# A change to a kernel

A Trainium2 kernel in raw Bass. Each change is traced through the code before it is run; then its result is given, and at the end why.

## The kernel

This version passes the check below. Parts that the changes do not touch are left out, as marked.

~~~python
from contextlib import ExitStack
import concourse.bass as bass
from concourse import mybir
F32 = mybir.dt.float32
F32R = mybir.dt.float32r
BF16 = mybir.dt.bfloat16
ALU = mybir.AluOpType
ACT = mybir.ActivationFunctionType
AX = mybir.AxisListType
ds = bass.ds
P = 128
HI, LO = 0, 1
PARTS = ((HI, HI), (LO, HI), (HI, LO))
# ... lines 14 to 16 left out
def run_steps(eng, step, total, period, first, ahead):
    loops = (total - first - ahead) // period
    for k in range(first):
        step(0, k)
    with eng.Fori(0, loops) as it:
        for k in range(first, first + period):
            step(it, k)
    for k in range(first, total - loops * period):
        step(loops, k)
def first_then_loop(eng, step, total):
    step(0)
    with eng.Fori(1, total) as i:
# ... lines 29 to 31 left out
def sandwich_kernel(nc, x_d, qkv1_d, wo1_d, qkvo2_d, ln_w_d, gate_d, moe_d, stack_d, out_d):
    B, TB, D = x_d.shape
# ... lines 34 to 40 stand in the diff
    E = gate_d.shape[2]
    EI = 176
    MG, _, MGC, _ = moe_d.shape
    TOPK = 4
    SCALE1 = float(DH1) ** -0.5
    SCALE2 = 192.0 ** -0.5
    WQKV2 = 3 * C * P
    QOFF = [0]
    for kj in range(TPB):
        QOFF.append(QOFF[-1] + TB - P * kj)
    POFF = [P * qi * (qi + 1) // 2 for qi in range(TPB + 1)]
    CAUSAL = QOFF[TPB]
    ctx = ExitStack()
    with ctx:
        def sb(stack, name, shape, dt=F32):
            return stack.enter_context(nc.sbuf_tensor(name, shape, dt))
        def sem(name):
            return ctx.enter_context(nc.semaphore(name))
        bank = [ctx.enter_context(nc.psum_tensor(f"bank{i}", [P, 512], F32)) for i in range(8)]
# ... lines 60 to 62 left out
        xT = sb(ctx, "xT", [P, 2, C, B * TB], F32R)
        ident = sb(ctx, "ident", [P, P])
        ident_b = sb(ctx, "ident_b", [P, P], BF16)
        mask_f = sb(ctx, "mask_f", [P, P])
        mask_b = sb(ctx, "mask_b", [P, P], BF16)
        ln_w = sb(ctx, "ln_w", [P, 2, C])
# ... lines 69 to 76 stand in the diff
        v1 = hs[:, :, :].rearrange("p t d -> p (t d)").rearrange("p (g k n) -> p g k n", g=G1, k=TPB)
        oT1 = acc[:, :, :].rearrange("p c t -> p (c t)").rearrange("p (g t) -> p g t", g=G1)
        q1_hl = xT[:, :, :, :].rearrange("p a c t -> p (a c t)").rearrange("p (g a t) -> p g a t", g=G1, a=2)
        with ExitStack() as l1:
            k1_hl = sb(l1, "k1_hl", [P, G1, 2, TB], F32R)
            v1_pad = sb(l1, "v1_pad", [P, TPB, GH, P])
            p1 = sb(l1, "p1", [P, 2, CAUSAL])
            pT1 = sb(l1, "pT1", [P, CAUSAL])
            stk = sb(l1, "stk", [P, 2, 2, TB], F32R)
            sel_raw = sb(l1, "sel_raw", [P, 16 * P])
# ... lines 87 to 102 stand in the diff
            stat2 = sb(l2, "stat2", [P, 3, 2, TPB])
        with ExitStack() as l3:
            xn2 = sb(l3, "xn2", [P, T, D])
            moe_hl = sb(l3, "moe_hl", [P, MGC, 2, 3 * C * P], F32R)
            sel_c = sb(l3, "sel_c", [64, MGC, P], F32R)
            sel_f = sb(l3, "sel_f", [64, MG, MGC, P])
# ... lines 109 to 116 left out
        x_in = [sem(f"x_in{b}") for b in range(B)]
        w1_in = sem("w1_in"); wo1_in = sem("wo1_in"); sel_in = sem("sel_in"); small_in = sem("small_in")
# ... lines 119 to 126 left out
        a1_exp = sem("a1_exp"); a1_rcp = sem("a1_rcp"); a1_norm = sem("a1_norm"); a1_t = sem("a1_t")
        a1_pta = sem("a1_pta"); a1_ptd = sem("a1_ptd"); a1_pv = sem("a1_pv"); a1_vpad = sem("a1_vpad")
        a1_zero = sem("a1_zero"); a1_o = sem("a1_o")
        m_y = sem("m_y"); m_ys = sem("m_ys"); m_u = sem("m_u"); m_nrm = sem("m_nrm"); m_x1 = sem("m_x1")
        m_hs = sem("m_hs"); m_xn = sem("m_xn"); m_tp = sem("m_tp"); m_hi = sem("m_hi"); m_lo = sem("m_lo")
        b_rawqkv = sem("b_rawqkv"); b_rawo = sem("b_rawo"); b_wqkv = sem("b_wqkv"); b_wo = sem("b_wo")
        b_qkv = sem("b_qkv"); b_hi = sem("b_hi"); b_lo = sem("b_lo"); b_s = sem("b_s"); b_max = sem("b_max")
        b_exp = sem("b_exp"); b_rcp = sem("b_rcp"); b_norm = sem("b_norm"); b_t = sem("b_t")
        b_pth = sem("b_pth"); b_ptl = sem("b_ptl"); b_pv = sem("b_pv"); b_oh = sem("b_oh"); b_ol = sem("b_ol")
        b_e = sem("b_e"); b_acc = sem("b_acc")
        r_tp = sem("r_tp"); r_hid = sem("r_hid"); r_xn = sem("r_xn"); r_tp2 = sem("r_tp2"); r_hi = sem("r_hi")
        r_lo = sem("r_lo"); r_lg = sem("r_lg"); r_sub = sem("r_sub"); r_exp = sem("r_exp"); r_w = sem("r_w")
        r_tp3 = sem("r_tp3"); r_wh = sem("r_wh"); r_wl = sem("r_wl"); r_gate = sem("r_gate")
        r_sel = sem("r_sel"); r_zero = sem("r_zero")
        e_raw = sem("e_raw"); e_split = sem("e_split"); e_g = sem("e_g"); e_w = sem("e_w"); e_u = sem("e_u")
        e_silu = sem("e_silu"); e_sw = sem("e_sw"); e_h = sem("e_h"); e_hh = sem("e_hh"); e_hlo = sem("e_hlo")
# ... lines 143 to 153 stand in the diff
                pool.sem_inc(pool_met, 1)
        def f32(ap):
            return ap.bitcast(F32)
# ... lines 157 to 162 stand in the diff
        u_out = xn2
        @block.sync
        def _(sp):
# ... lines 166 to 188 stand in the diff
                sp.wait_ge(e_split, g * MGC)
                sp.dma_start(raw_moe[:, :, :], moe_d[ds(g, 1)].rearrange("a p c n -> p (a c) n"))\
                    .then_inc(e_raw, 16)
            for b in range(B):
                sp.wait_ge(f_out, b + 1)
                sp.dma_start(out_d[b].rearrange("(j p) d -> p j d", p=P),
                             u_out[:, TPB * b:TPB * (b + 1), :]).then_inc(stored, 16)
            sp.wait_ge(stored, 16 * B)
        @block.gpsimd
        def _(pool):
# ... lines 199 to 216 left out
            def step1(it, k):
# ... lines 218 to 220 left out
                if not isinstance(n, int) or (n >= 2 and n + GH - 2 < N1):
                    pool_wait(pool, a1_pv, (n - 1) * TPB)
# ... lines 223 to 226 left out
            pool.memset(acc[:, :, :], 0.0).then_inc(b_acc0, 1)
            meet(pool, 2)
            def split2(raw, hl, count, done):
                pool.tensor_copy(hl[:, HI, :], raw[:, :]).then_inc(b_half, 1)
                pool_wait(pool, b_half, count)
                pool.tensor_tensor(hl[:, LO, :], raw[:, :], f32(hl[:, HI, :]), ALU.subtract).then_inc(done, 1)
            pool_wait(pool, b_rawqkv, 16)
            split2(raw_qkv, w2_hl, 1, b_wqkv)
# ... lines 235 to 255 stand in the diff
            pool.wait_ge(r_sel, 1)
            cnt = 1
            for half in range(2):
                part = sel_f[32 * half:32 * half + 32, :, :, :].rearrange("p g c n -> p (g c n)")
                width = MG * MGC * P
                for base, sign in ((0, 1), (EI - 1, -1)):
                    pool.affine_select(out=part, in_=part, compare_op=ALU.is_ge, fill=0.0, base=base,
                                       pattern=[[sign, width]], channel_multiplier=-sign * EI).then_inc(r_sel, 1)
# ... lines 264 to 277 stand in the diff
                n = it * PER3 + k
                static = isinstance(n, int)
                if not static or n < NE:
                    pool_wait(pool, e_hh, n + 1)
                    pool.tensor_tensor(h_hl[:, k % 2, LO, :], h_t[:, k % 2, :], f32(h_hl[:, k % 2, HI, :]),
                                       ALU.subtract).then_inc(e_hlo, 1)
                m = k - 2
                if 0 <= m < PER3 and m // MGC == B - 1 and (not static or it + 1 < MG):
# ... lines 286 to 292 stand in the diff
            roots = [0]
            def take_root():
# ... lines 295 to 299 left out
            act.activation(sel[:, :], sel_raw[:, :], ACT.Copy).then_inc(sel_ok, 1)
            act.wait_ge(gate_in, 16)
            act.activation(gate_hl[:, HI, :, :], gate_raw[:, :, :], ACT.Copy).then_inc(gate_ok, 1)
            def project(b):
                for c in range(C):
# ... lines 305 to 307 left out
                    act.activation(xT1[:, c, :], bank[c][:, :], ACT.Copy).then_inc(ph1_xT, 1)
# ... lines 309 to 313 left out
                for i in range(2):
                    act.wait_ge(ph1_mm, b * 6 + (5 + i))
                    for c in range(C):
                        ins = act.activation(
                            v1[:, b * 2 + c, 2 * i:2 * i + 2, :],
                            bank[6 + i][:, :].rearrange("p (j c n) -> p c j n", j=2, c=C)[:, c], ACT.Copy)
                    ins.then_inc(ph1_v, 1)
            first_then_loop(act, project, B)
            meet(act, 0)
# ... lines 323 to 329 stand in the diff
                if static and n == 0:
                    take_stack(0, 0)
                def exp(t):
                    qi = TPB - 1 - t
# ... lines 334 to 340 stand in the diff
                    kj = TPB - 1 - t
# ... lines 342 to 348 stand in the diff
                    exp(0)
                    exp(1)
                if values:
                    take_pt(1)
                if softmax:
# ... lines 354 to 357 left out
                if k % 2 == 0 and (not static or n // 2 + 1 < N1 // 2):
                    if not static or n >= 2:
                        act.wait_ge(a1_s, n * TPB)
# ... lines 361 to 371 left out
            for b in range(B):
                for c in range(C):
                    act.wait_ge(m_tp, b * C + c + 1)
                    act.activation(xT[:, HI, c, TB * b:TB * (b + 1)], bank[b * C + c][:, :], ACT.Copy,
# ... lines 376 to 424 stand in the diff
                    act.wait_ge(r_tp2, b * C + c + 1)
                    act.activation(xT[:, HI, c, TB * b:TB * (b + 1)], bank[b * C + c][:, :], ACT.Copy,
                                   scale=ln_w[:, 1, c:c + 1]).then_inc(r_hi, 1)
            act.wait_ge(r_sub, 1)
            act.activation(pr[:, :, :], lg[:, :, :], ACT.Exp).then_inc(r_exp, 1)
            act.wait_ge(r_zero, 1)
            for b in range(B):
# ... lines 432 to 440 stand in the diff
                act.activation(h_s[:, k % 2, :], bank[k % 2][:, :], ACT.Silu).then_inc(e_silu, 1)
                act.wait_ge(e_h, n + 1)
# ... lines 443 to 449 stand in the diff
            links = [0]
            def link(*instructions):
                for ins in instructions:
                    ins.then_inc(chain, 1)
# ... lines 454 to 486 left out
            def project(b):
                if later(b):
                    dve.wait_ge(ph1_tp, b * C)
                for j in range(TPB):
                    dve.tensor_scalar(xn1[:, j, :], x_sb[:, b * TPB + j, :], sm[:, 0, ds(b * TPB + j, 1)],
                                      sm[:, 1, ds(b * TPB + j, 1)], ALU.subtract, ALU.mult).then_inc(ph1_xn, 1)
                for m in range(4):
                    dst, scale = (q1_hl, SCALE1) if m < 2 else (k1_hl, 1.0)
# ... lines 495 to 500 left out
            def step1(it, k):
                n = it * GH + k
                static = isinstance(n, int)
# ... lines 504 to 518 stand in the diff
                    row_max(1)
                if values:
                    take_pt(0)
                if softmax:
# ... lines 523 to 526 left out
                if softmax:
                    dve.wait_ge(a1_exp, n * TPB + TPB)
                    dve.reciprocal(stat1[:, 2, k % 2, :], stat1[:, 1, k % 2, :]).then_inc(a1_rcp, 1)
                    dve.wait_ge(a1_rcp, n + 1)
                    for t in range(TPB):
                        qi = TPB - 1 - t
                        pt = p1[:, k % 2, POFF[qi]:POFF[qi + 1]]
                        dve.tensor_scalar(pt, pt, stat1[:, 2, k % 2, t:t + 1], None, ALU.mult)\
# ... lines 535 to 541 stand in the diff
                dve.wait_ge(m_ys, g + 1)
                link(*[dve.bn_stats(st6[:, i, :], y_sb[:, i, :]) for i in (2 * g, 2 * g + 1)])
            row_stats(LN_EPS)
            link(*[dve.tensor_scalar(u_sb[:, i, :], y_sb[:, i, :], mean[:, i:i + 1], rstd[:, i:i + 1],
                                     ALU.subtract, ALU.mult) for i in range(T)])
# ... lines 547 to 554 left out
            for i in range(T):
                dve.tensor_scalar(y_sb[:, i, :], hs[:, i, :], rstd[:, i:i + 1], None, ALU.mult).then_inc(m_xn, 1)
            dve.wait_ge(small_in, 16)
            for b in range(B):
                for c in range(C):
                    dve.wait_ge(m_hi, b * C + c + 1)
                    cols = slice(TB * b, TB * (b + 1))
                    dve.scalar_tensor_tensor(xT[:, LO, c, cols], bank[b * C + c][:, :], ln_w[:, 0, c:c + 1],
# ... lines 563 to 587 stand in the diff
                            dve.wait_ge(b_acc0, 1)
# ... lines 589 to 610 stand in the diff
                two = hs[:, 2 * g:2 * g + 2, :].rearrange("p j d -> p (j d)")
                dve.tensor_tensor(two, two, bank[g][:, :], ALU.add).then_inc(r_hid, 1)
# ... lines 613 to 615 left out
            for i in range(T):
                dve.tensor_scalar(xn2[:, i, :], hs[:, i, :], rstd[:, i:i + 1], None, ALU.mult).then_inc(r_xn, 1)
            for b in range(B):
                for c in range(C):
                    dve.wait_ge(r_hi, b * C + c + 1)
                    cols = slice(TB * b, TB * (b + 1))
                    dve.scalar_tensor_tensor(xT[:, LO, c, cols], bank[b * C + c][:, :], ln_w[:, 1, c:c + 1],
                                             f32(xT[:, HI, c, cols]), ALU.mult, ALU.subtract).then_inc(r_lo, 1)
# ... lines 624 to 691 left out
        def _(pe):
            def product(out, pairs, start=True, stop=True, **kw):
# ... lines 694 to 701 stand in the diff
            def project(b):
                pe.wait_ge(ph1_xn, b * TPB + TPB)
                if later(b):
                    pe.wait_ge(ph1_xT, b * C)
                for c in range(C):
                    for j in range(TPB):
                        ins = pe.transpose(bank[c][:, P * j:P * (j + 1)], xn1[:, j, P * c:P * (c + 1)], ident[:, :])
                    ins.then_inc(ph1_tp, 1)
# ... lines 710 to 717 left out
                for i in range(2):
                    for j in (0, 1):
                        rows = slice(P * (2 * i + j), P * (2 * i + j + 1))
                        ins = product(bank[6 + i][:, D * j:D * (j + 1)],
                                      [(xT1[:, c, rows], qkv1[:, c, 2 * D:3 * D]) for c in range(C)])
                    ins.then_inc(ph1_mm, 1)
            first_then_loop(pe, project, B)
            pe.wait_ge(sel_ok, 1)
# ... lines 726 to 732 stand in the diff
                n = it * GH + k
                static = isinstance(n, int)
                softmax, values = not static or n < N1, not static or n >= 1
                head, prev = k % GH, (k - 1) % GH
                if static and n == 0:
                    stack(0, 0)
                def scores(t):
                    qi = TPB - 1 - t
# ... lines 741 to 753 stand in the diff
                    if not static or n >= 2 or t >= 2:
# ... lines 755 to 761 stand in the diff
                def values_of(t):
                    kj = TPB - 1 - t
                    pe.wait_ge(a1_pta if t % 2 else a1_ptd, n * 2 + (t // 2 - 1))
                    if t == 0:
# ... lines 766 to 772 stand in the diff
                    scores(0)
                    scores(1)
                if values:
                    turn(0)
# ... lines 777 to 787 stand in the diff
                    values_of(2)
                    values_of(3)
                if k % 2 == 0 and (not static or n // 2 + 1 < N1 // 2):
                    pe.wait_ge(a1_stk, n + 2)
                    stack(it + (k + 2) // GH, (k // 2 + 1) % PAIRS1)
            run_steps(pe, step1, N1 + 1, GH, 2, 5)
            meet(pe, 1)
            pe.wait_ge(wo1_in, 16)
            for g in range(T // 2):
                for r in range(2):
                    b, j = divmod(2 * g + r, TPB)
                    ins = product(bank[g][:, D * r:D * (r + 1)],
                                  [(oT1[:, 2 * b + c, P * j:P * (j + 1)], wo1[:, c, :]) for c in range(C)])
                ins.then_inc(m_y, 1)
            def turn_all(src, ready, done):
                for b in range(B):
                    pe.wait_ge(ready, TPB * (b + 1))
                    for c in range(C):
                        for j in range(TPB):
                            ins = pe.transpose(bank[b * C + c][:, P * j:P * (j + 1)],
                                               src[:, TPB * b + j, P * c:P * (c + 1)], ident[:, :])
                        ins.then_inc(done, 1)
            def turn_acc(done):
                for g in range(T // 2):
                    for r in range(2):
                        for c in range(C):
                            i = 2 * g + r
                            ins = pe.transpose(bank[g][:, D * r + P * c:D * r + P * (c + 1)],
                                               acc[:, c, P * i:P * (i + 1)], ident[:, :])
                    ins.then_inc(done, 1)
            pe.wait_ge(m_ys, T // 2)
# ... lines 819 to 845 stand in the diff
                    kj = TPB - 1 - t
# ... lines 847 to 907 stand in the diff
            turn_all(xn2, r_xn, r_tp2)
            pe.wait_ge(r_lo, B * C)
            pe.wait_ge(gate_lo, 1)
            for i in range(T):
                ins = product(bank[0][:, E * i:E * (i + 1)],
                              [(xT[:, s, c, P * i:P * (i + 1)], gate_hl[:, m, c, :])
                               for c in range(C) for s, m in PARTS])
            ins.then_inc(r_lg, 1)
            pe.wait_ge(r_w, 2)
            for b in range(B):
                for j in range(TPB):
                    ins = pe.transpose(bank[1 + b][0:E + 2, P * j:P * (j + 1)], wtok[:, TPB * b + j, :], ident[:, :])
                ins.then_inc(r_tp3, 1)
# ... lines 921 to 953 left out
def kernel(**inputs):
# ... lines 955 to 958 left out
    D = x.shape[2]
    C = D // P
    def rows(w):
        w = np.asarray(w)
        return w.T.reshape(w.shape[1] // P, P, w.shape[0]).transpose(1, 0, 2)
    qkv1 = np.concatenate([rows(inputs[f"L0_attn_{n}"]) for n in ("Wq", "Wk", "Wv")], axis=2)
    wo1 = rows(inputs["L0_attn_Wo"])
    q_w, kv_w = rows(inputs["L0_ffn_q_w"]), rows(inputs["L0_ffn_kv_w"])
    H2 = 16
    q_w = q_w.reshape(P, C, H2, 192)[..., :P]
# ... lines 969 to 976 stand in the diff
    sh1, sh2 = np.asarray(inputs["L0_ffn_sh_gu_w"]), np.asarray(inputs["L0_ffn_sh_down_w"])
    EI, SI = w1.shape[1] // 2, sh2.shape[1]
    MG, MGC = 5, 5
    pad = np.zeros((MG * MGC * P - w1.shape[0] * EI - SI, D), w1.dtype)
    g_w = rows(np.concatenate([w1[:, :EI].reshape(-1, D), sh1[:SI], pad]))
    u_w = rows(np.concatenate([w1[:, EI:].reshape(-1, D), sh1[SI:], pad]))
# ... lines 983 to 986 left out
    for pair in range(4):
# ... lines 988 to 1002 left out
~~~

## The check

Each version is built for the chip and then run in the instruction-level simulator with its race detector on. The run must end, and the outputs must be finite and agree with the reference within bounds. A version can fail by a data race, a semaphore race, a deadlock, NaN or inf, wrong values, a read of memory that it has not written, or a refusal by the build. The simulator fills memory that was never written with NaN and refuses most reads of bytes that still belong to an earlier tile. The race detector takes semaphore waits and drains, with what follows from them, as order. Queue order serves between TensorE's matmuls and transposes, except in the row-tile case below; on another engine it does not order a compute instruction's write after an earlier compute instruction's read, whatever the distance. It also counts as data races, when nothing orders them, two engines on one PSUM bank and 32-partition quadrant, reads included; two matmuls from different row tiles of one tiling mode into one bank and quadrant; and two Pool instructions in which different Q7 cores both read or both write the same 16 partitions, the cores being counted from each operand's start partition. A wait on an engine's compute instruction covers its earlier compute instructions. Most reads of SBUF or PSUM bytes last written under another tensor's name are refused, padding included.

## Change 1, to the kernel above

~~~diff
--- before.py
+++ after.py
@@ -34,7 +34,7 @@
     C = D // P
     T = B * TB // P
     TPB = TB // P
-    H1, H2 = 16, qkvo2_d.shape[0]
+    H1, H2 = 16, 2 * qkvo2_d.shape[0]
     DH1 = D // H1
     GH = P // DH1
     G1 = B * H1 // GH
@@ -69,8 +69,8 @@
         gate_raw = sb(ctx, "gate_raw", [P, C, E])
         gate_hl = sb(ctx, "gate_hl", [P, 2, C, E], F32R)
         wo1 = sb(ctx, "wo1", [P, C, D])
-        raw_qkv = sb(ctx, "raw_qkv", [P, WQKV2])
-        raw_o = sb(ctx, "raw_o", [P, D])
+        raw_qkv = sb(ctx, "raw_qkv", [P, 2 * WQKV2])
+        raw_o = sb(ctx, "raw_o", [P, 2 * D])
         raw_moe = sb(ctx, "raw_moe", [P, MGC, 3 * C * P])
         st6 = sb(ctx, "st6", [P, T, 6])
         sm = sb(ctx, "sm", [P, 12, T])
@@ -87,16 +87,16 @@
             sel = sb(l1, "sel", [P, 16 * P], F32R)
             xn1 = sb(l1, "xn1", [P, TPB, D])
             xT1 = sb(l1, "xT1", [P, C, TB])
-            qkv1 = sb(l1, "qkv1", [P, C, 3 * D])
+            qkv1 = p1[:, :, :].rearrange("p a n -> p (a n)")[:, 0:C * 3 * D].rearrange("p (c n) -> p c n", c=C)
             stat1 = sb(l1, "stat1", [P, 3, 2, TPB])
         with ExitStack() as l12:
             y_sb = sb(l12, "y_sb", [P, T, D])
             u_sb = sb(l12, "u_sb", [P, T, D])
         with ExitStack() as l2:
-            w2_hl = sb(l2, "w2_hl", [P, 2, WQKV2], F32R)
-            wo2_hl = sb(l2, "wo2_hl", [P, 2, D], F32R)
+            w2_hl = sb(l2, "w2_hl", [P, 2, 2 * WQKV2], F32R)
+            wo2_hl = sb(l2, "wo2_hl", [P, 2, 2 * D], F32R)
             qk2 = sb(l2, "qk2", [P, 2, 2, TB], F32R)
-            v2 = sb(l2, "v2", [P, 2, 2, TB], F32R)
+            v2 = sb(l2, "v2", [P, 2, 2, TPB, 2 * P], F32R)
             p2 = sb(l2, "p2", [P, 2, CAUSAL])
             pT2 = sb(l2, "pT2", [P, 2, CAUSAL], F32R)
             o2 = sb(l2, "o2", [P, 2, TB], F32R)
@@ -143,11 +143,20 @@
         e_dn = sem("e_dn"); e_acc = sem("e_acc")
         f_tp = sem("f_tp"); f_y = sem("f_y"); f_u = sem("f_u"); f_nrm = sem("f_nrm"); f_out = sem("f_out")
         stored = sem("stored")
-        b_half = sem("b_half"); b_acc0 = sem("b_acc0"); e_half = sem("e_half"); gate_ok = sem("gate_ok"); gate_lo = sem("gate_lo"); gate_in = sem("gate_in")
+        b_half = sem("b_half"); b_acc0 = sem("b_acc0"); e_half = sem("e_half"); e_sel = sem("e_sel"); gate_ok = sem("gate_ok"); gate_lo = sem("gate_lo"); gate_in = sem("gate_in")
         fence = [sem(f"fence{i}") for i in range(4)]
         def meet(eng, i):
             eng.drain().then_inc(fence[i], 1)
             eng.wait_ge(fence[i], 5)
+        S1_BANK, S1_COL = (0, 1, 2, 2), (0, 0, 0, 2 * P)
+        PT1_BANK, STK_BANK, O1_BANK = (3, 4), (5, 6), 7
+        def s1(t):
+            return bank[S1_BANK[t]][:, S1_COL[t]:S1_COL[t] + P * (TPB - t)]
+        def s2(t):
+            return bank[t][:, 0:P * (TPB - t)]
+        def v2_half(k, part):
+            j = 2 - 2 * (k % 2)
+            return v2[:, k // 2 % 2, part, j:j + 2, :].rearrange("p j n -> p (j n)")
         def pool_wait(pool, sem_, value):
             pool.wait_ge(sem_, value)
             if not isinstance(value, int):
@@ -157,6 +166,7 @@
         block = ctx.enter_context(nc.Block())
         PAIRS1 = GH // 2
         N1 = G1 * GH
+        PER2 = 2 * B
         N2 = H2 * B
         PER3 = B * MGC
         NE = MG * PER3
@@ -166,23 +176,23 @@
             for b in range(B):
                 sp.dma_start(x_sb[:, TPB * b:TPB * (b + 1), :],
                              x_d[b].rearrange("(j p) d -> p j d", p=P)).then_inc(x_in[b], 16)
-            sp.dma_start(qkv1[:, :, :], qkv1_d).then_inc(w1_in, 16)
+            sp.dma_start(qkv1, qkv1_d).then_inc(w1_in, 16)
             sp.dma_start(sel_raw[:, :], stack_d).then_inc(sel_in, 16)
             sp.dma_start(wo1[:, :, :], wo1_d).then_inc(wo1_in, 16)
             sp.dma_start(ln_w[:, :, :], ln_w_d).then_inc(small_in, 16)
             sp.dma_start(gate_raw[:, :, :], gate_d).then_inc(gate_in, 16)
-            sp.dma_start(raw_qkv[:, :], qkvo2_d[0, :, 0:WQKV2]).then_inc(b_rawqkv, 16)
-            sp.dma_start(raw_o[:, :], qkvo2_d[0, :, WQKV2:]).then_inc(b_rawo, 16)
+            sp.dma_start(raw_qkv[:, :], qkvo2_d[0, :, 0:2 * WQKV2]).then_inc(b_rawqkv, 16)
+            sp.dma_start(raw_o[:, :], qkvo2_d[0, :, 2 * WQKV2:]).then_inc(b_rawo, 16)
             sp.dma_start(raw_moe[:, :, :], moe_d[0]).then_inc(e_raw, 16)
             meet(sp, 0)
             meet(sp, 1)
             meet(sp, 2)
-            with sp.Fori(1, H2) as h:
+            with sp.Fori(1, H2 // 2) as h:
                 sp.wait_ge(b_wqkv, h * 1)
-                sp.dma_start(raw_qkv[:, :], qkvo2_d[ds(h, 1), :, 0:WQKV2].rearrange("a p n -> p (a n)"))\
+                sp.dma_start(raw_qkv[:, :], qkvo2_d[ds(h, 1), :, 0:2 * WQKV2].rearrange("a p n -> p (a n)"))\
                     .then_inc(b_rawqkv, 16)
                 sp.wait_ge(b_wo, h * 1)
-                sp.dma_start(raw_o[:, :], qkvo2_d[ds(h, 1), :, WQKV2:].rearrange("a p n -> p (a n)"))\
+                sp.dma_start(raw_o[:, :], qkvo2_d[ds(h, 1), :, 2 * WQKV2:].rearrange("a p n -> p (a n)"))\
                     .then_inc(b_rawo, 16)
             meet(sp, 3)
             with sp.Fori(1, MG) as g:
@@ -235,21 +245,21 @@
             pool_wait(pool, b_rawo, 16)
             split2(raw_o, wo2_hl, 2, b_wo)
             def step2(it, k):
-                n = it * B + k
+                n = it * PER2 + k
                 static = isinstance(n, int)
-                if static and n >= N2:
+                if static and n >= N2 + 2:
                     return
-                if k % B == B - 1 and (not static or n + 1 < N2):
-                    head = it + (k + 1) // B
-                    pool_wait(pool, b_rawqkv, head * 16 + 16)
+                if k % PER2 == PER2 - 1 and (not static or n + 1 < N2):
+                    pair = it + (k + 1) // PER2
+                    pool_wait(pool, b_rawqkv, pair * 16 + 16)
                     pool_wait(pool, b_qkv, n * 3 + 3)
-                    split2(raw_qkv, w2_hl, head * 2 + 1, b_wqkv)
-                if k % B == 1 and (not static or n > B):
-                    head = it + k // B
-                    pool_wait(pool, b_rawo, head * 16 + 16)
+                    split2(raw_qkv, w2_hl, pair * 2 + 1, b_wqkv)
+                if k % PER2 == 1 and (not static or PER2 < n < N2):
+                    pair = it + k // PER2
+                    pool_wait(pool, b_rawo, pair * 16 + 16)
                     pool_wait(pool, b_e, (n - 1) * C)
-                    split2(raw_o, wo2_hl, head * 2 + 2, b_wo)
-            run_steps(pool, step2, N2, B, 2, 2)
+                    split2(raw_o, wo2_hl, pair * 2 + 2, b_wo)
+            run_steps(pool, step2, N2, PER2, 2, 2)
             meet(pool, 3)
             pool.memset(sel_f[:, :, :, :], 1.0).then_inc(r_sel, 1)
             pool.memset(f32(wT[:, :]), 0.0).then_inc(r_zero, 1)
@@ -264,14 +274,13 @@
                     cnt += 1
                     pool.wait_ge(r_sel, cnt)
             def split_moe(g, c, count):
-                pool.tensor_copy(sel_c[:, c, :], sel_f[:, g, c, :]).then_inc(e_half, 1)
-                pool.tensor_copy(moe_hl[:, c, HI, :], raw_moe[:, c, :]).then_inc(e_half, 1)
+                pool.tensor_copy(sel_c[:, c, :], sel_f[:, g, c, :]).then_inc(e_sel, 1)
                 pool_wait(pool, e_half, count)
                 pool.tensor_tensor(moe_hl[:, c, LO, :], raw_moe[:, c, :], f32(moe_hl[:, c, HI, :]),
                                    ALU.subtract).then_inc(e_split, 1)
             pool_wait(pool, e_raw, 16)
             for c in range(MGC):
-                split_moe(0, c, 2 * c + 2)
+                split_moe(0, c, c + 1)
             pool.wait_ge(r_tp, T // 2)
             pool.memset(acc[:, :, :], 0.0).then_inc(r_zero, 1)
             def step3(it, k):
@@ -286,7 +295,7 @@
                     c = m % MGC
                     pool_wait(pool, e_raw, it * 16 + 32)
                     pool_wait(pool, e_dn, (n - 1) * C)
-                    split_moe(it + 1, c, it * (2 * MGC) + (2 * MGC + 2 * c + 2))
+                    split_moe(it + 1, c, it * MGC + (MGC + c + 1))
             run_steps(pool, step3, NE + 2, PER3, 2, 4)
         @block.scalar
         def _(act):
@@ -323,7 +332,7 @@
             def take_stack(m_par, count):
                 for w in range(2):
                     act.wait_ge(a1_sel, count + w + 1)
-                    act.activation(stk[:, m_par, w, :], bank[4 + w][:, :], ACT.Copy).then_inc(a1_stk, 1)
+                    act.activation(stk[:, m_par, w, :], bank[STK_BANK[w]][:, :], ACT.Copy).then_inc(a1_stk, 1)
             def step1(it, k):
                 n = it * GH + k
                 static = isinstance(n, int)
@@ -334,7 +343,7 @@
                     act.wait_ge(a1_max, n * TPB + (t + 1))
                     if t == 0 and (not static or n >= 2):
                         act.wait_ge(a1_t, (n - 1) * TPB)
-                    act.activation(p1[:, k % 2, POFF[qi]:POFF[qi + 1]], bank[t % 2][:, 0:P * (qi + 1)], ACT.Exp,
+                    act.activation(p1[:, k % 2, POFF[qi]:POFF[qi + 1]], s1(t), ACT.Exp,
                                    bias=stat1[:, 0, k % 2, t:t + 1],
                                    accum_out=stat1[:, 1, k % 2, t:t + 1]).then_inc(a1_exp, 1)
                 def take_pt(t):
@@ -342,7 +351,7 @@
                     act.wait_ge(a1_t, n * TPB + (t + 1 - TPB))
                     if not static or n >= 2:
                         act.wait_ge(a1_pv, n * TPB + (t + 1 - 2 * TPB))
-                    act.activation(pT1[:, QOFF[kj]:QOFF[kj + 1]], bank[2 + t % 2][:, 0:TB - P * kj], ACT.Copy)\
+                    act.activation(pT1[:, QOFF[kj]:QOFF[kj + 1]], bank[PT1_BANK[t % 2]][:, 0:TB - P * kj], ACT.Copy)\
                        .then_inc(a1_pta, 1)
                 softmax, values = not static or n < N1, not static or n >= 1
                 if softmax:
@@ -376,49 +385,51 @@
                                    scale=ln_w[:, 0, c:c + 1]).then_inc(m_hi, 1)
             meet(act, 2)
             def step2(it, k):
-                n = it * B + k
+                n = it * PER2 + k
                 static = isinstance(n, int)
-                par = (k - 1) % 2
-                if not static or n < N2:
+                here, prev = not static or n < N2, not static or 1 <= n <= N2
+                if here:
                     for i in range(3):
                         act.wait_ge(b_qkv, n * 3 + (i + 1))
                         if i == 0 and (not static or n >= 1):
                             act.wait_ge(b_s, n * TPB)
-                        if i == 2 and (not static or n >= 2):
-                            act.wait_ge(b_pv, (n - 1) * TPB)
-                        dst = v2[:, k % 2, HI, :] if i == 2 else qk2[:, i, HI, :]
+                        if i == 2 and k % 2 == 0 and (not static or n >= 4):
+                            act.wait_ge(b_pv, (n - 2) * TPB)
+                        dst = v2_half(k, HI) if i == 2 else qk2[:, i, HI, :]
                         act.activation(dst, bank[4 + i][:, :], ACT.Copy, scale=(SCALE2 if i == 0 else 1.0))\
                            .then_inc(b_hi, 1)
-                for t in range(TPB):
-                    if not static or 1 <= n <= N2:
+                if prev:
+                    for t in range(TPB):
                         kj = TPB - 1 - t
                         act.wait_ge(b_t, n * TPB + (t + 1 - TPB))
                         if not static or n >= 2:
                             act.wait_ge(b_pv, n * TPB + (t + 1 - 2 * TPB))
-                        act.activation(pT2[:, HI, QOFF[kj]:QOFF[kj + 1]], bank[2 + t % 2][:, 0:TB - P * kj],
+                        act.activation(pT2[:, HI, QOFF[kj]:QOFF[kj + 1]], bank[t][:, 0:TB - P * kj],
                                        ACT.Copy).then_inc(b_pth, 1)
-                if not static or n < N2:
+                if here:
                     for t in range(TPB):
                         qi = TPB - 1 - t
                         act.wait_ge(b_max, n * TPB + (t + 1))
                         if t == 0 and (not static or n >= 2):
                             act.wait_ge(b_t, (n - 1) * TPB)
-                        act.activation(p2[:, k % 2, POFF[qi]:POFF[qi + 1]], bank[t % 2][:, 0:P * (qi + 1)],
+                        act.activation(p2[:, k % 2, POFF[qi]:POFF[qi + 1]], s2(t),
                                        ACT.Exp, bias=stat2[:, 0, k % 2, t:t + 1],
                                        accum_out=stat2[:, 1, k % 2, t:t + 1]).then_inc(b_exp, 1)
-                if not static or n < N2:
                     act.wait_ge(b_rcp, n + 1)
                     for t in range(TPB):
                         qi = TPB - 1 - t
                         pt = p2[:, k % 2, POFF[qi]:POFF[qi + 1]]
                         act.activation(pt, pt, ACT.Copy, scale=stat2[:, 2, k % 2, t:t + 1]).then_inc(b_norm, 1)
-                if not static or 1 <= n <= N2:
+                if prev:
                     act.wait_ge(b_pv, n * TPB)
                     if not static or n >= 2:
                         act.wait_ge(b_e, (n - 1) * C)
                     act.activation(o2[:, HI, :], bank[7][:, :], ACT.Copy).then_inc(b_oh, 1)
-            run_steps(act, step2, N2 + 2, B, 2, 4)
+            run_steps(act, step2, N2 + 2, PER2, 4, 4)
             meet(act, 3)
+            act.wait_ge(e_raw, 16)
+            for c in range(MGC):
+                act.activation(moe_hl[:, c, HI, :], raw_moe[:, c, :], ACT.Copy).then_inc(e_half, 1)
             take_root()
             for b in range(B):
                 for c in range(C):
@@ -432,9 +443,16 @@
                 act.wait_ge(r_tp3, b + 1)
                 act.activation(wT[0:E + 2, TB * b:TB * (b + 1)], bank[1 + b][0:E + 2, :], ACT.Copy)\
                    .then_inc(r_wh, 1)
+            def moe_hi(c):
+                act.activation(moe_hl[:, c, HI, :], raw_moe[:, c, :], ACT.Copy).then_inc(e_half, 1)
             def step3(it, k):
                 n = it * PER3 + k
                 static = isinstance(n, int)
+                m = k - 2
+                if 0 <= m < PER3 and m // MGC == B - 1 and (not static or it + 1 < MG):
+                    act.wait_ge(e_raw, it * 16 + 32)
+                    act.wait_ge(e_dn, (n - 1) * C)
+                    moe_hi(m % MGC)
                 if static and n >= NE:
                     return
                 act.wait_ge(e_g, n + 1)
@@ -443,7 +461,7 @@
                 if not static or n >= 2:
                     act.wait_ge(e_dn, (n - 1) * C)
                 act.activation(h_hl[:, k % 2, HI, :], h_t[:, k % 2, :], ACT.Copy).then_inc(e_hh, 1)
-            run_steps(act, step3, NE, PER3, 2, 2)
+            run_steps(act, step3, NE, PER3, 2, 3)
             take_root()
         @block.vector
         def _(dve):
@@ -504,15 +522,15 @@
                 softmax, values = not static or n < N1, not static or n >= 1
                 def row_max(t):
                     qi = TPB - 1 - t
-                    dve.wait_ge(a1_s, n * TPB + (t + 1))
-                    dve.tensor_reduce(stat1[:, 0, k % 2, t:t + 1], bank[t % 2][:, 0:P * (qi + 1)], AX.X, ALU.max,
+                    dve.wait_ge(a1_s, n * TPB + (t + 1 if t < 2 else TPB))
+                    dve.tensor_reduce(stat1[:, 0, k % 2, t:t + 1], s1(t), AX.X, ALU.max,
                                       negate=True).then_inc(a1_max, 1)
                 def take_pt(t):
                     kj = TPB - 1 - t
                     dve.wait_ge(a1_t, n * TPB + (t + 1 - TPB))
                     if not static or n >= 2:
                         dve.wait_ge(a1_pv, n * TPB + (t + 1 - 2 * TPB))
-                    dve.tensor_copy(pT1[:, QOFF[kj]:QOFF[kj + 1]], bank[2 + t % 2][:, 0:TB - P * kj])\
+                    dve.tensor_copy(pT1[:, QOFF[kj]:QOFF[kj + 1]], bank[PT1_BANK[t % 2]][:, 0:TB - P * kj])\
                        .then_inc(a1_ptd, 1)
                 if softmax:
                     row_max(0)
@@ -535,7 +553,7 @@
                            .then_inc(a1_norm, 1)
                 if k % GH == 0 and (not static or n >= 1):
                     dve.wait_ge(a1_pv, n * TPB)
-                    dve.tensor_copy(oT1[:, it + (k // GH - 1), :], bank[6][:, :]).then_inc(a1_o, 1)
+                    dve.tensor_copy(oT1[:, it + (k // GH - 1), :], bank[O1_BANK][:, :]).then_inc(a1_o, 1)
             run_steps(dve, step1, N1 + 1, GH, 2, 5)
             meet(dve, 1)
             for g in range(T // 2):
@@ -563,25 +581,28 @@
                                              f32(xT[:, HI, c, cols]), ALU.mult, ALU.subtract).then_inc(m_lo, 1)
             meet(dve, 2)
             def step2(it, k):
-                n = it * B + k
+                n = it * PER2 + k
                 static = isinstance(n, int)
-                values = not static or 1 <= n <= N2
-                def take_pt(t):
-                    kj = TPB - 1 - t
-                    dve.wait_ge(b_pth, n * TPB + (t + 1 - TPB))
-                    dve.tensor_tensor(pT2[:, LO, QOFF[kj]:QOFF[kj + 1]], bank[2 + t % 2][:, 0:TB - P * kj],
-                                      f32(pT2[:, HI, QOFF[kj]:QOFF[kj + 1]]), ALU.subtract).then_inc(b_ptl, 1)
-                if not static or n < N2:
+                here, prev = not static or n < N2, not static or 1 <= n <= N2
+                if here:
                     for i in range(3):
                         dve.wait_ge(b_hi, n * 3 + (i + 1))
-                        dst = v2[:, k % 2] if i == 2 else qk2[:, i]
-                        dve.scalar_tensor_tensor(dst[:, LO, :], bank[4 + i][:, :], SCALE2 if i == 0 else 1.0,
-                                                 f32(dst[:, HI, :]), ALU.mult, ALU.subtract).then_inc(b_lo, 1)
-                if values:
-                    take_pt(0)
-                    take_pt(1)
+                        hi, lo = (v2_half(k, HI), v2_half(k, LO)) if i == 2 else (qk2[:, i, HI, :], qk2[:, i, LO, :])
+                        dve.scalar_tensor_tensor(lo, bank[4 + i][:, :], SCALE2 if i == 0 else 1.0,
+                                                 f32(hi), ALU.mult, ALU.subtract).then_inc(b_lo, 1)
+                if prev:
+                    for t in range(TPB):
+                        kj = TPB - 1 - t
+                        dve.wait_ge(b_pth, n * TPB + (t + 1 - TPB))
+                        dve.tensor_tensor(pT2[:, LO, QOFF[kj]:QOFF[kj + 1]], bank[t][:, 0:TB - P * kj],
+                                          f32(pT2[:, HI, QOFF[kj]:QOFF[kj + 1]]), ALU.subtract).then_inc(b_ptl, 1)
+                if here:
+                    for t in range(TPB):
+                        dve.wait_ge(b_s, n * TPB + (t + 1))
+                        dve.tensor_reduce(stat2[:, 0, k % 2, t:t + 1], s2(t), AX.X,
+                                          ALU.max, negate=True).then_inc(b_max, 1)
                 if not static or n >= 2:
-                    b = (k - 2) % B
+                    b = (k - 2) // 2 % B
                     for c in range(C):
                         dve.wait_ge(b_e, n * C + (c + 1 - 2 * C))
                         if static and n == 2 and c == 0:
@@ -589,22 +610,14 @@
                         cols = slice(TB * b, TB * (b + 1))
                         dve.tensor_tensor(acc[:, c, cols], acc[:, c, cols], bank[4 + c][:, :], ALU.add)\
                            .then_inc(b_acc, 1)
-                if values:
-                    take_pt(2)
-                    take_pt(3)
-                if not static or n < N2:
-                    for t in range(TPB):
-                        qi = TPB - 1 - t
-                        dve.wait_ge(b_s, n * TPB + (t + 1))
-                        dve.tensor_reduce(stat2[:, 0, k % 2, t:t + 1], bank[t % 2][:, 0:P * (qi + 1)], AX.X,
-                                          ALU.max, negate=True).then_inc(b_max, 1)
+                if here:
                     dve.wait_ge(b_exp, n * TPB + TPB)
                     dve.reciprocal(stat2[:, 2, k % 2, :], stat2[:, 1, k % 2, :]).then_inc(b_rcp, 1)
-                if values:
+                if prev:
                     dve.wait_ge(b_oh, n * 1)
                     dve.tensor_tensor(o2[:, LO, :], bank[7][:, :], f32(o2[:, HI, :]), ALU.subtract)\
                        .then_inc(b_ol, 1)
-            run_steps(dve, step2, N2 + 2, B, 3, 4)
+            run_steps(dve, step2, N2 + 2, PER2, 4, 4)
             meet(dve, 3)
             for g in range(T // 2):
                 dve.wait_ge(r_tp, g + 1)
@@ -694,8 +707,8 @@
                 for i, (a, b) in enumerate(pairs):
                     ins = pe.matmul(out, a, b, start=start and i == 0, stop=stop and i == len(pairs) - 1, **kw)
                 return ins
-            def mask_diagonal(t, qi):
-                pe.matmul(bank[t % 2][:, P * qi:P * (qi + 1)], ident_b[:, :], mask_b[:, :], start=True, stop=False,
+            def mask_diagonal(scores, qi):
+                pe.matmul(scores[:, P * qi:P * (qi + 1)], ident_b[:, :], mask_b[:, :], start=True, stop=False,
                           skip_group_check=True)
             pe.wait_ge(const, 6)
             pe.wait_ge(w1_in, 16)
@@ -726,7 +739,7 @@
             meet(pe, 0)
             def stack(g, pair):
                 for w, src in enumerate((q1_hl, k1_hl)):
-                    product(bank[4 + w][:, :],
+                    product(bank[STK_BANK[w]][:, :],
                             [(sel[:, P * (4 * pair + 2 * w + a):P * (4 * pair + 2 * w + a + 1)], src[:, g, a, :])
                              for a in (HI, LO)]).then_inc(a1_sel, 1)
             def step1(it, k):
@@ -741,13 +754,12 @@
                     rows = slice(64 * (k % 2), 64 * (k % 2) + 64)
                     if t == 0:
                         pe.wait_ge(a1_stk, n + (2 - k % 2))
-                    if not static or n * TPB + t >= 2:
-                        pe.wait_ge(a1_exp, n * TPB + (t - 1))
+                    if not static or n >= 1:
+                        pe.wait_ge(a1_exp, n * TPB + (t + 1 if t < 2 else TPB) - TPB)
                     m = (k // 2) % 2
-                    mask_diagonal(t, qi)
-                    pe.matmul(bank[t % 2][:, 0:P * (qi + 1)], stk[rows, m, 0, P * qi:P * (qi + 1)],
-                              stk[rows, m, 1, 0:P * (qi + 1)], start=False, stop=True, skip_group_check=True)\
-                        .then_inc(a1_s, 1)
+                    mask_diagonal(s1(t), qi)
+                    pe.matmul(s1(t), stk[rows, m, 0, P * qi:P * (qi + 1)], stk[rows, m, 1, 0:P * (qi + 1)],
+                              start=False, stop=True, skip_group_check=True).then_inc(a1_s, 1)
                 def turn(t):
                     kj = TPB - 1 - t
                     pe.wait_ge(a1_norm, n * TPB + (t + 1 - TPB))
@@ -755,7 +767,7 @@
                         taken = a1_pta if t % 2 else a1_ptd
                         pe.wait_ge(taken, n * 2 + (t // 2 - 2))
                     for qi in range(kj, TPB):
-                        ins = pe.transpose(bank[2 + t % 2][:, P * (qi - kj):P * (qi - kj + 1)],
+                        ins = pe.transpose(bank[PT1_BANK[t % 2]][:, P * (qi - kj):P * (qi - kj + 1)],
                                            p1[:, (k - 1) % 2, POFF[qi] + P * kj:POFF[qi] + P * (kj + 1)],
                                            ident[:, :])
                     ins.then_inc(a1_t, 1)
@@ -766,7 +778,7 @@
                         pe.wait_ge(a1_vpad, n * 1)
                         if prev == 0 and (not static or n > GH):
                             pe.wait_ge(a1_o, it + (k - 1) // GH)
-                    pe.matmul(bank[6][:, P * kj:TB], v1_pad[:, kj, prev, :], pT1[:, QOFF[kj]:QOFF[kj + 1]],
+                    pe.matmul(bank[O1_BANK][:, P * kj:TB], v1_pad[:, kj, prev, :], pT1[:, QOFF[kj]:QOFF[kj + 1]],
                               start=(prev == 0 and t == 0), stop=(prev == GH - 1 and t == TPB - 1),
                               skip_group_check=True).then_inc(a1_pv, 1)
                 if softmax:
@@ -777,11 +789,9 @@
                     turn(1)
                 if softmax:
                     scores(2)
+                    scores(3)
                 if values:
                     values_of(0)
-                if softmax:
-                    scores(3)
-                if values:
                     turn(2)
                     values_of(1)
                     turn(3)
@@ -819,27 +829,25 @@
             turn_all(y_sb, m_xn, m_tp)
             meet(pe, 2)
             def step2(it, k):
-                n = it * B + k
+                n = it * PER2 + k
                 static = isinstance(n, int)
                 here = not static or n < N2
                 prev = not static or 1 <= n <= N2
-                b = k % B
+                b, head = k // 2 % B, k % 2
                 def turn(t):
                     kj = TPB - 1 - t
                     pe.wait_ge(b_norm, n * TPB + (t + 1 - TPB))
-                    if not static or n >= 2 or t >= 2:
-                        pe.wait_ge(b_ptl, n * TPB + (t - 1 - TPB))
                     for qi in range(kj, TPB):
-                        ins = pe.transpose(bank[2 + t % 2][:, P * (qi - kj):P * (qi - kj + 1)],
+                        ins = pe.transpose(bank[t][:, P * (qi - kj):P * (qi - kj + 1)],
                                            p2[:, (k - 1) % 2, POFF[qi] + P * kj:POFF[qi] + P * (kj + 1)],
                                            ident[:, :])
                     ins.then_inc(b_t, 1)
                 def scores(t):
                     qi = TPB - 1 - t
-                    if not static or n * TPB + t >= 2:
-                        pe.wait_ge(b_exp, n * TPB + (t - 1))
-                    mask_diagonal(t, qi)
-                    product(bank[t % 2][:, 0:P * (qi + 1)],
+                    if prev:
+                        pe.wait_ge(b_ptl, n * TPB + (t + 1 - TPB))
+                    mask_diagonal(s2(t), qi)
+                    product(s2(t),
                             [(qk2[:, 0, s, P * qi:P * (qi + 1)], qk2[:, 1, m, 0:P * (qi + 1)]) for s, m in PARTS],
                             start=False, skip_group_check=True).then_inc(b_s, 1)
                 def values_of(t):
@@ -847,61 +855,55 @@
                     pe.wait_ge(b_ptl, n * TPB + (t + 1 - TPB))
                     if t == 0 and (not static or n >= 2):
                         pe.wait_ge(b_ol, n - 1)
+                    if t == 2 and k % 2 == 1 and here:
+                        pe.wait_ge(b_lo, n * 3 + 3)
+                    own = slice(P * ((k - 1) % 2), P * ((k - 1) % 2 + 1))
                     product(bank[7][:, P * kj:TB],
-                            [(v2[:, (k - 1) % 2, s, P * kj:P * (kj + 1)], pT2[:, m, QOFF[kj]:QOFF[kj + 1]])
+                            [(v2[:, (k - 1) // 2 % 2, s, kj, own], pT2[:, m, QOFF[kj]:QOFF[kj + 1]])
                              for s, m in PARTS], start=(t == 0), stop=(t == TPB - 1), skip_group_check=True)\
                         .then_inc(b_pv, 1)
                 if here:
-                    if b == 0:
-                        pe.wait_ge(b_wqkv, it + (k // B + 1))
+                    if b == 0 and head == 0:
+                        pe.wait_ge(b_wqkv, it + (k // PER2 + 1))
                     for i in range(2):
                         if not static or n >= 1:
                             pe.wait_ge(b_lo, n * 3 + (i - 2))
                         if not static or n >= 3:
                             pe.wait_ge(b_acc, n * C + (i + 1 - 3 * C))
                         product(bank[4 + i][:, :],
-                                [(w2_hl[:, s, P * (C * i + c):P * (C * i + c + 1)], xT[:, m, c, TB * b:TB * (b + 1)])
+                                [(w2_hl[:, s, P * (C * (2 * i + head) + c):P * (C * (2 * i + head) + c + 1)],
+                                  xT[:, m, c, TB * b:TB * (b + 1)])
                                  for c in range(C) for s, m in PARTS]).then_inc(b_qkv, 1)
                     if not static or n >= 1:
                         pe.wait_ge(b_lo, n * 3)
-                    for j in range(TPB):
-                        rows = slice(TB * b + P * j, TB * b + P * (j + 1))
-                        ins = product(bank[6][:, P * j:P * (j + 1)],
-                                      [(xT[:, s, c, rows], w2_hl[:, m, P * (2 * C + c):P * (2 * C + c + 1)])
+                    for j in (0, 1):
+                        first = TB * b + P * (2 - 2 * head + j)
+                        ins = product(bank[6][:, 2 * P * j:2 * P * (j + 1)],
+                                      [(xT[:, s, c, first:first + P],
+                                        w2_hl[:, m, P * (4 * C + 2 * c):P * (4 * C + 2 * c + 2)])
                                        for c in range(C) for s, m in PARTS])
                     ins.then_inc(b_qkv, 1)
                 if prev:
-                    turn(0)
-                    turn(1)
+                    for t in range(TPB):
+                        turn(t)
                 if not static or n >= 2:
-                    if b == 2:
-                        pe.wait_ge(b_wo, it + ((k - 2) // B + 1))
+                    if k % PER2 == 2:
+                        pe.wait_ge(b_wo, it + ((k - 2) // PER2 + 1))
                     pe.wait_ge(b_ol, n - 1)
                     for c in range(C):
                         pe.wait_ge(b_lo, n * 3 + (c + 1) if here else N2 * 3)
                         if not static or n >= 3:
                             pe.wait_ge(b_acc, n * C + (c + 1 - 3 * C))
-                        product(bank[4 + c][:, :], [(wo2_hl[:, s, P * c:P * (c + 1)], o2[:, m, :]) for s, m in PARTS])\
-                            .then_inc(b_e, 1)
-                if prev:
-                    turn(2)
-                    turn(3)
+                        product(bank[4 + c][:, :], [(wo2_hl[:, s, D * head + P * c:D * head + P * (c + 1)], o2[:, m, :])
+                                                    for s, m in PARTS]).then_inc(b_e, 1)
                 if here:
                     pe.wait_ge(b_lo, n * 3 + 2)
-                    scores(0)
-                    scores(1)
+                    for t in range(TPB):
+                        scores(t)
                 if prev:
-                    values_of(0)
-                    values_of(1)
-                if here:
-                    scores(2)
-                if prev:
-                    values_of(2)
-                if here:
-                    scores(3)
-                if prev:
-                    values_of(3)
-            run_steps(pe, step2, N2 + 2, B, 3, 4)
+                    for t in range(TPB):
+                        values_of(t)
+            run_steps(pe, step2, N2 + 2, PER2, 4, 4)
             meet(pe, 3)
             turn_acc(r_tp)
             pe.wait_ge(r_hid, T // 2)
@@ -969,8 +971,10 @@
     k_w = kv_w[..., :H2 * P].reshape(P, C, H2, P)
     v_w = kv_w[..., H2 * P:2 * H2 * P].reshape(P, C, H2, P)
     o_w = rows(inputs["L0_ffn_o_w"]).transpose(1, 0, 2)
-    heads = [a.transpose(2, 0, 1, 3).reshape(H2, P, C * P) for a in (q_w, k_w, v_w)]
-    qkvo2 = np.concatenate(heads + [o_w], axis=2)
+    q_w, k_w, v_w = (a.reshape(P, C, H2 // 2, 2, P) for a in (q_w, k_w, v_w))
+    parts = [a.transpose(2, 0, 3, 1, 4) for a in (q_w, k_w)] + [v_w.transpose(2, 0, 1, 3, 4),
+                                                                o_w.reshape(H2 // 2, 2, P, D).transpose(0, 2, 1, 3)]
+    qkvo2 = np.concatenate([a.reshape(H2 // 2, P, -1) for a in parts], axis=2)
     ln_w = np.stack([np.asarray(inputs[f"L0_ffn_ln{i}_w"]).reshape(C, P).T for i in (1, 2)], axis=1)
     gate = rows(inputs["L0_ffn_gate_w"])
     w1, w2 = np.asarray(inputs["L0_ffn_w1"]), np.asarray(inputs["L0_ffn_w2"])
~~~

### Trace

1. Hunks in order.
 - H2 becomes 16 from 8 packed pairs. raw_qkv and raw_o double.
 - qkv1 becomes a view of p1. w2_hl and wo2_hl double; v2 gets token blocks with two heads side by side.
 - e_sel is new; helpers s1, s2, v2_half, PT1_BANK, STK_BANK, O1_BANK are added; PER2 = 2B.
 - SP: sizes, and a loop over H2 // 2 pairs.
 - Pool: step2 per pair, and split_moe loses its HI copy.
 - ACT: step1 reads s1(t), step2 follows new banks, and the HI copy of moe_hl arrives with e_half.
 - DVE: row_max reads s1(t), with the wait changed for t = 2; step2 is reordered.
 - PE: scores, turn, stack and values change banks in step1; step2 changes banks, waits and order.
 - Host: weights are packed by pairs of heads.

2. Shapes. The head-group structure gives D = 256, C = 2, TB = 512 and TPB = 4: `bank[6 + i]` holds two blocks of D columns, and the `oT1` view and `bank[b * C + c]` agree with B = 4. Then GH = 8 and CAUSAL = 1280. Does qkv1 fit in p1? p1 has 2 × 1280 = 2560 words per partition and the view needs C·3·D = 1536. The first p1 write comes in step1, after `meet(act, 0)`, where all five engines drain. PE's reads of qkv1 end before that. Closed.

3. Space. The common buffers grow 3072 + 1024 bytes. l1 loses 6144. l2 grows 6144 + 2048, with v2 unchanged at 2048 words. The printed l2 buffers stay about 57 KiB against about 97 KiB in l1, so l2 is not the tall stack. The total cannot be formed from the printed lines.

4. Step1 scores in PSUM. s1(0) is bank 0 columns 0–511, s1(1) bank 1 columns 0–383, s1(2) bank 2 columns 0–255, s1(3) bank 2 columns 256–383. Does the second group's start in bank 2 damage the first? `mask_diagonal(s1(3), 0)` has start=True and clears the bits of the whole bank (the Trainium skill's page on PSUM), but not the data. By then the t = 2 group is complete in PE order, so its sums stand. Nothing accumulates onto it afterwards. Closed.

5. PE writes against readers in bank 2. `row_max` waits `a1_s, n * TPB + (t + 1 if t < 2 else TPB)`, so DVE first reads bank 2 after both products. PE's scores(2) and scores(3) wait `a1_exp` for n·4, which means all exps of n−1. For n = 1 that is 4. The row maxima precede those exps. PE against the readers is closed.

6. DVE and ACT in bank 2. Are row_max(3) and exp(2) ordered? For n = 0, DVE's row_max(2) raises a1_max to 3. row_max(3) waits only a1_s ≥ 4, already met for row_max(2), then reads bank 2 columns 256–383 on all partitions. ACT's exp(2) waits `a1_max, n * TPB + (t + 1)` = 3 and reads `s1(t)`, bank 2 columns 0–255, on all partitions. a1_max reaches 3 when row_max(2) completes, with row_max(3) still to run. exp(2) therefore starts beside row_max(3).

7. Could another wait order them? row_max has no wait on a1_exp, and exp's printed waits are a1_max, plus a1_t for t = 0 when n ≥ 2. On n = 0 `values` is false, so the take_pt calls, which might link the engines, are absent. The left-out lines 354–357 and 523–526 hold the remaining calls of exp and row_max; the bodies of both functions are printed. The next printed DVE wait, `a1_exp, n * TPB + TPB`, comes after all four maxima. The old bank[t % 2] gave t = 2 and t = 3 different banks, and there this pair had nothing to collide on. The Trainium skill's PSUM page names ScalarE read with VectorE read on one bank and quadrant as PSUM_COLLISION, even at disjoint columns; the check counts it too. The finding is a race on every trip, first at n = 0.

8. A middle trip, n = 5: row_max(2) raises a1_max to 23 and exp(2) waits for 23, while row_max(3) raises it to 24. A chain through PE does not help: on ACT, take_pt(1) depends on turn(1), which waits a1_norm of n−1, all of it before row_max(3) of n. Last softmax trip, n = N1−1: the same.

9. Other step1 banks. The pT1 banks are 3 and 4, the stacks 5 and 6, the output 7. `oT1` is copied from bank[O1_BANK], and PE waits a1_o before the next group. Closed.

10. Step2 banks. turn(t) writes bank t after b_norm of the same score block, which follows its exp and its row maximum. ACT copies HI, then DVE subtracts after b_pth. scores(t) waits b_ptl for 4n + t − 3, so bank t is free. Here each t has its own bank, and DVE and ACT alternate by b_max. Closed.

11. v2. For even k the half j = 2, 3 is written, for odd k j = 0, 1. values_of on odd k takes kj = 3, 2 from the earlier half, and at t = 2 waits `b_lo, n * 3 + 3` for the later one. Reuse of the slot at n = 4 waits b_pv ≥ 8, which covers values of heads 0 and 1. Closed.

12. Pair weights. At n = 7 Pool waits b_qkv ≥ 24, so all eight steps have read w2_hl. At n = 9 it waits b_e ≥ 16, the output products of heads 0–7. PE takes the new wo2_hl at k % 8 = 2 with b_wo. Closed.

13. MoE. ACT's HI copy is read by Pool after e_half = c + 1. SP overwrites raw_moe after e_split, which follows e_half. sel_c is written before e_split in Pool's queue, and a wait on e_split covers it. ACT's loop count is (100 − 5) // 20 = 4, the same as Pool's (102 − 6) // 20. The e_dn wait for (n−1)·2 needs only work of steps before n. Closed.

14. Weighing. No cycle and no wrong index was found in step2 or the MoE part. The fault met first is bank 2 in step1: row_max(3) on DVE beside exp(2) on ACT, unordered on every trip from n = 0. The forecast is a PSUM bank conflict reported as a data race.

Verdict before the run: it fails with a data race (chance of passing: 6 in 100).

### Result

The version failed with a data race.

~~~text
PsumBankConflict: PSUM bank conflict (core 0): Activation READ(bank2) and the earlier DVE READ(bank2) both use PSUM bank 2, partitions 0-31, and nothing orders them: the earlier instruction is DVE instruction #66 and engine Activation is only synchronized with DVE instructions through #65.
Prior Instruction I-2621 : DVE TensorReduce wait:S[a1_s]>=4 out=[dt.float32@stat1_set+3:[[24, 128], [1, 1]]] in=[dt.float32@bank2_set+256:[[512, 128], [1, 128]]] op=AluOpType.max axis=AxisListType.X negate=True  update:S[a1_max]++1
Current Instruction I-719 : ACT Activation wait:S[a1_max]>=3 out=[dt.float32@p1_set+128:[[2560, 128], [1, 256]], dt.float32@stat1_set+10:[[24, 128], [1, 1]]] in=[dt.float32@bank2_set:[[512, 128], [1, 256]], dt.float32@stat1_set+2:[[24, 128], [1, 1]], 1, 0] func=ActivationFunctionType.Exp  update:S[a1_exp]++1
~~~

## Trying a fix

Step 6 found this fault. DVE #66 is row_max(3), reading bank2_set+256 after a1_s>=4; the ACT instruction is exp(2), held only by a1_max>=3. The repair must make exp(2) wait for all four maxima, keeping the shared bank.

~~~diff
--- before.py
+++ after.py
@@ -341,5 +341,5 @@
                 def exp(t):
                     qi = TPB - 1 - t
-                    act.wait_ge(a1_max, n * TPB + (t + 1))
+                    act.wait_ge(a1_max, n * TPB + (t + 1 if t < 2 else TPB))
                     if t == 0 and (not static or n >= 2):
                         act.wait_ge(a1_t, (n - 1) * TPB)
~~~

For t = 2 the wait becomes 4n + 4, so both DVE reads of bank 2 end before either ACT read; PE's next writes there already wait for every exp of n - 1. row_max(3) needs only PE's scores, which wait for earlier exps, so no cycle is visible, though left-out call lines leave a little doubt. The larger risk is a fault in step2 or the MoE split that the early stop hid; recounting their waits shows none. Chance of passing: 85 in 100.

The patched version passed the check.

The run confirms that one longer wait orders the pair; the patched version was not run on a chip. It cures the fault and gives up only the start of exp(2) beside row_max(3). No other printed place needs mending. The forecast's "row_max(3) needs only PE's scores" is false: take_pt(0), with waits on `a1_t` and `a1_pv`, stands ahead of it on DVE, and the scores also wait for `a1_stk`. "The repair must make exp(2) wait" is too strict as well: a wait of row_max(3) for exp(2) would also order the pair with the bank still shared (not run).

## Why change 1 failed

The Trainium skill's page on PSUM has a ScalarE and a VectorE read of one bank and quadrant raise PSUM_COLLISION even at disjoint columns, and the colliding readers mostly get wrong data. Before the change `bank[t % 2]` put t = 2 and t = 3 in different banks, which protected the same wait. A chip would be harmed whenever the two reads overlap in time (not run).

The trace in hindsight. The forecast was right, and steps 6 and 7 decided it. Recounted: 20 and 3 at n = 5 give 23, and 24 follows; the MoE loops give (100 − 5) // 20 = 4 and (102 − 6) // 20 = 4. Step 3 is false on v2: it grows from 2·2·512 = 2048 words to 2·2·4·256 = 4096, so l2 grows by a further 8192 bytes and its printed buffers come to about 64 KiB, against about 95 KiB in l1 (65,632 and 97,376 bytes). Step 3 also gives thousands of bytes as KiB in its 57 and 97. Its conclusion, that l2 is not the tall stack, still stands, and the fault does not depend on it. Step 12 is false in calling the products that b_e ≥ 16 covers those of heads 0–7: n counts steps, so they are the two heads of the first pair over four batches. Its waits are right. Step 2 took GH = 8 and B = 4 from shapes partly left out. Step 7 rested in part on the left-out calls; the message settles that nothing there orders the pair. The patched version keeps step2 and the MoE part as the change wrote them, so what the trace closed there holds in the check.

To carry over. When two blocks share one PSUM bank and 32-partition quadrant, check every pair of accesses from different engines, two reads at disjoint columns included. Here a wait that counts one block's maximum no longer keeps ScalarE off the bank while VectorE reads the other block.
